# A change to a kernel

A Trainium2 kernel in Tile. Each change is traced through the code before it is run; then its result is given, and at the end why.

## The inputs

From the reference program:

~~~python
kernel_name = 'mk_seq_postln_d2_jaxref_r4_2f2ebc'
~~~

The reference program's inputs, by name, type and shape:

~~~text
L0_attn_x: float32 [8, 512, 256]
L0_attn_past_kv: float32 [16, 16, 16]
L0_attn_W_qkv: float32 [256, 768]
L0_attn_gn_weight: float32 [16]
L0_attn_gn_bias: float32 [16]
L0_ffn_W_fc: float32 [1024, 256]
L0_ffn_ln_w: float32 [1024]
L0_ffn_ln_b: float32 [1024]
L0_ffn_W_proj: float32 [256, 1024]
L1_attn_Wq: float32 [256, 256]
L1_attn_Wk: float32 [256, 256]
L1_attn_Wv: float32 [256, 256]
L1_attn_lambda_params: float32 [4]
L1_attn_g1: float32 [256]
L1_attn_g2: float32 [16]
L1_attn_g3: float32 [256]
L1_attn_W1: float32 [256, 256]
L1_attn_W2: float32 [256, 256]
L1_ffn_w_router: float32 [256, 8]
L1_ffn_wi: float32 [8, 256, 1024]
L1_ffn_wo: float32 [8, 1024, 256]
~~~

## The kernel

This version passes the check below. Parts that the changes do not touch are left out, as marked.

~~~python
import bisect
import heapq
from contextlib import ExitStack
import numpy as np
import concourse.bass as bass
import concourse.tile as tile
from concourse import mybir
from concourse._compat import with_exitstack
F32 = mybir.dt.float32
F32R = mybir.dt.float32r
I32 = mybir.dt.int32
AF = mybir.ActivationFunctionType
ALU = mybir.AluOpType
AX = mybir.AxisListType
PSUM = bass.MemoryType.PSUM
DRAM = bass.MemoryType.DRAM
P = 128
B, S, D = 8, 512, 256
NC = S // P
NK = D // P
H, HD = 16, 16
FF = 1024
NF = FF // P
E = 8
G = 2
NT = B * S // P
CAP = 160
TT = NT // G
TG = TT * P
NE2 = E // 2
NSLOT = NE2 * 3 * P
NJ = NSLOT // P
COLS = [P, P, 2 * CAP - 2 * P]
LN_EPS = 1e-5
RMS_EPS = float(np.finfo(np.float32).eps)
LAMBDA_INIT = 0.8 - 0.6 * float(np.exp(-0.3 * 0))
QK_SCALE = 1.0 / float(np.sqrt(D // 2))
PAST_SCALE = float(H * HD)
KEY_MIN = -87.33654
def _constants():
    gamma = 1.0 - 2.0 ** (-5.0 - np.arange(H, dtype=np.float64))
    i = np.arange(P)
    hp = i // HD
    heads2 = np.stack([hp, hp + 8], 1)
    other = heads2[(i + P // 2) % P]
    begin = np.arange(E) // 2 * 3 * P + np.arange(E) % 2 * CAP
    tabs = {
        "ident": np.eye(P),
        "triu": i[:, None] <= i[None, :],
        "ones": np.ones((P, P)),
        "qdec": gamma[heads2][:, :, None] ** i[None, None, :],
        "qinv": gamma[heads2][:, :, None] ** -i.astype(np.float64)[None, None, :],
        "gdec": gamma[other] ** P,
        "blockg": (hp[:, None] % 4 == hp[None, :64])[:, None, :] * (gamma[other] ** P)[:, :, None],
        "headsel": heads2[:, :, None] == np.arange(H)[None, None, :],
        "parity": np.stack([hp % 2 == 0, hp % 2 == 1], 1),
        "second": np.stack([i % HD >= HD // 2, i % HD < HD // 2], 1),
        "tokmask": (i[:, None] % 8 == i[None, :] % 8) * QK_SCALE,
        "iotam": np.tile(np.arange(E) - E, (P, 1)),
        "base": np.tile((begin + P - 1) / P, (P, 1)),
        "limit": np.tile(begin + P - 1 + CAP, (P, 1)),
        "foursel": (i[:, None] % 32 == np.arange(2 * NJ)[None, :]),
        "iota": np.tile(i, (P, 1)),
        "tokid": np.arange(TT)[None, :] * P + i[:, None] + 1,
    }
    at, n = {}, 0
    for k, v in tabs.items():
        w = v.size // P
        at[k] = (n, n + w)
        n += w
    flat = np.concatenate([np.asarray(v, np.float32).reshape(P, -1) for v in tabs.values()], 1)
    return np.ascontiguousarray(flat), at
@with_exitstack
def tile_layers(ctx: ExitStack, tc: tile.TileContext, ins, out, at):
    nc = tc.nc
    x_d = ins["L0_attn_x"]
    cpool = ctx.enter_context(tc.tile_pool(name="const", bufs=1))
    dram = ctx.enter_context(tc.tile_pool(name="dram", bufs=1, space=DRAM))
    psum = ctx.enter_context(tc.tile_pool(name="psum", bufs=2, space=PSUM))
    def bc(ap, axis, n):
        shape = list(ap.shape)
        return ap.unsqueeze(axis).to_broadcast(shape[:axis] + [n] + shape[axis:])
    first = cpool.tile([P, P], F32, name="cst_ident")
    nc.sync.dma_start(out=first, in_=ins["constants"][:, at["ident"][0] : at["ident"][1]])
    n_const = max(b for _, b in at.values())
    cst = cpool.tile([P, n_const - P], F32, name="cst")
    def table(k, *dims):
        if k == "ident":
            return first
        v = cst[:, at[k][0] - P : at[k][1] - P]
        if len(dims) == 1:
            return v.rearrange("p (a b) -> p a b", a=dims[0])
        return v
# ... lines 94 to 97 left out
    iotam, base, limit = table("iotam"), table("base"), table("limit")
    iota, tokid, second = table("iota"), table("tokid"), table("second")
    mhalf = cpool.tile([P, 1], F32, name="mhalf")
    nc.vector.memset(mhalf, -0.5)
    x3_d = [dram.tile([TG + P, D], F32, name=f"x3_d{g}") for g in range(G)]
    y_d = [dram.tile([TG + P, D], F32, name=f"y_d{g}") for g in range(G)]
    qk_d = [dram.tile([2 * D, S], F32, name=f"qk_d{i}") for i in range(2)]
    v_d = [dram.tile([P, S * D // P], F32, name=f"v_d{i}") for i in range(2)]
    def rows_of(d, b):
        g, r = divmod(b * S, TG)
        return d[g][r : r + S, :].rearrange("(c p) d -> p c d", p=P)
    ACT, DVE, POOL, SP, GELU, EXP, DVS, POOLD = range(8)
    TABLE = 1.3
    OVERLAP = {ACT: 0.1, DVE: 0.08, POOL: 0.03, SP: 0.0}
    HOP, HOP_PE = 0.05, 0.2
    PE_OUT = 0.141
    HELD = 1e9
    LAND = 1.9
    V, A, GP, T = nc.vector, nc.scalar, nc.gpsimd, nc.tensor
    M4, AQ = 4, 10
    NVZ, XH = 2, 2
    HH = 2
    SCM = 8
    XB, TB, EX, B8 = 4, 3, 5, 2
    EW = 3
    class Plan:
# ... lines 124 to 130 left out
        loaded = None
        landed = 0.0
        free = {
            k: [(0.0, i) for i in range(n)] for k, n in dict(
# ... lines 135 to 143 left out
    def claim(tag, n=1):
        got = sorted(Plan.free[tag])
        assert len(got) >= n, tag
        Plan.free[tag] = got[n:]
        Plan.claims.setdefault((Plan.stream, tag), []).extend(got[:n])
        return got[n - 1][0]
    def claimed(tag):
        if not Plan.claims.get((Plan.stream, tag)):
            claim(tag)
        return Plan.claims[Plan.stream, tag].pop(0)
    def slot_tile(pool, tag, shape, name, dtype=F32):
        t, i = claimed(tag)
        new = pool.tile(shape, dtype, tag=f"{tag}_{i}", bufs=1, name=name)
        Plan.slot_of[id(new)] = new, tag, i, t
        return new
    def give(held, t):
        _, tag, i, _ = Plan.slot_of.pop(id(held))
        Plan.free[tag].append((t, i))
    def op(engine, cost, t, fn, *args, use=None, drop=None, bank=None, **kw):
        if engine in (GELU, EXP):
            cost += 0.0 if engine == Plan.loaded else TABLE
            engine, Plan.loaded = ACT, engine
        users = [engine]
        if engine in (DVS, POOL):
            users.append("port")
        engine = users[0] = {DVS: DVE, POOLD: POOL}.get(engine, engine)
        t = max(t + HOP, Plan.flushed)
        if use is not None:
            t = max(t, Plan.slot_of[id(use)][3] + HOP)
        length = max(cost - OVERLAP[engine], 0.05)
        found = False
        while not found:
            found = True
            for user in users:
                for a, b in Plan.busy[user]:
                    if t + length <= a:
                        break
                    if b > t:
                        t, found = b, False
        for user in users:
            bisect.insort(Plan.busy[user], (t, t + length))
            while Plan.busy[user][0][1] < Plan.t - 30.0:
                Plan.busy[user].pop(0)
        Plan.count += 1
        heapq.heappush(Plan.events, (t, Plan.count, lambda: fn(*args, **kw)))
        t += cost
        if drop is not None:
            give(drop, t)
        if bank is not None:
            release(bank, t)
        return t
    def flush(t):
        Plan.flushed = max(t, Plan.flushed)
        while Plan.events and Plan.events[0][0] < t:
            heapq.heappop(Plan.events)[2]()
    def pe(cost):
        start = max(Plan.now, Plan.t)
        if start - Plan.now > 1.5:
            Plan.slow = start + (1.5 if start - Plan.now < 3.0 else 8.0)
        cost += min(max(Plan.slow - start, 0.0) / 2, cost)
        Plan.now = Plan.t = start + cost
        return Plan.now + PE_OUT
    def bank(name):
        i = Plan.banks.index(min(Plan.banks))
        assert Plan.banks[i] < HELD, name
        ps = psum.tile([P, 512], F32, tag=f"bank{i}", bufs=1, name=name)
        Plan.bank_of[id(ps)] = ps, i
        Plan.banks[i] = HELD
        return ps
    def release(ps, t):
        Plan.banks[Plan.bank_of.pop(id(ps))[1]] = t
    def need(t, n=1):
        while True:
            r = max(t + HOP_PE, sorted(Plan.banks)[n - 1] + HOP if n else 0.0)
            yield "pe", r if r < HELD else Plan.t + 0.5
            if not n or sorted(Plan.banks)[n - 1] <= Plan.t + 1e-6:
                return
    def need_scores(t, n):
        yield from need(t, n=n)
        while len(Plan.free["scm"]) < 4:
            yield "pe", Plan.t + 0.3
            yield from need(t, n=n)
    def hold(tag):
        while not Plan.free[tag] or min(Plan.free[tag])[0] > Plan.t:
            yield "pe", max(min(Plan.free[tag], default=(0.0, 0))[0], Plan.t + 0.3)
        claim(tag)
    def hold_later(tag):
        while not Plan.free[tag] or min(Plan.free[tag])[0] > Plan.t:
            yield later(max(min(Plan.free[tag], default=(0.0, 0))[0], Plan.t + 0.3))
        claim(tag)
    def later(t):
        return "other", t
# ... lines 236 to 286 left out
    def power(n):
        return {1: 0.54, 2: 0.68}.get(n, 1.02)
    def rsqrt(dst, src, scale, eps, t, bank=None):
        t = op(
            DVE if bank else DVS, 0.17, t, V.tensor_scalar, dst, src, scale, eps, ALU.mult, ALU.add,
            bank=bank,
        )
        return op(
            POOL, power(dst.shape[-1]), t,
            GP.tensor_tensor, dst, dst, mhalf.to_broadcast(list(dst.shape)), ALU.pow,
        )
    def rsqrt_wide(pool, dst, src, scale, eps):
        shape = list(dst.shape)
        v = pool.tile(shape, F32, tag="nw_v", name="nw_v")
        t = pool.tile(shape, F32, tag="nw_t", name="nw_t")
        nc.vector.tensor_scalar(v, src, scale, eps, ALU.mult, ALU.add)
        nc.vector.tensor_scalar(
            dst.bitcast(I32), v.bitcast(I32), -0.5, float(0x5F3759DF), ALU.mult, ALU.add
        )
        for _ in range(3):
            nc.vector.tensor_tensor(t, dst, dst, ALU.mult)
            nc.vector.scalar_tensor_tensor(t, t, -0.5, v, ALU.mult, ALU.mult)
            nc.vector.scalar_tensor_tensor(dst, t, 1.5, dst, ALU.add, ALU.mult)
    def transposed(dst, src, t, view=lambda ps: ps, cost=0.44, copy=0.59):
        done = 0.0
        for k in range(NK):
            yield from need(t)
            ps = bank("tp")
            for c in range(NC):
                T.transpose(ps[:, c * P : (c + 1) * P], src[:, c, k * P : (k + 1) * P], ident)
            e = op(ACT, copy, pe(cost), A.copy, dst[:, k], view(ps), bank=ps)
            done = max(done, e)
        return done
# ... lines 320 to 324 left out
        def stats(c):
            nc.vector.bn_stats(st[:, c, :], src[:, c, :])
            nc.vector.bn_aggr(mv[:, c, :], st[:, c, :])
        for c in range(NC):
            t = op(DVE, 0.61, ts[c], stats, c, use=ln)
        ready = t = rsqrt(rs, mv[:, :, 1], 1.0, LN_EPS, t)
# ... lines 331 to 352 left out
    NJK = 2 * TT
    chosen = {}
    def choose(b, pool):
        g, t0 = divmod(b * NC, TT)
        if t0 == 0:
            table = pool.tile([P, E * (1 + NJK) + NJK], F32, tag="chosen", bufs=G, name=f"chosen_{g}")
            M = table[:, : E * (1 + NJK)].rearrange("p (e j) -> p e j", e=E)
# ... lines 360 to 366 left out
        def shift():
            nc.vector.tensor_reduce(one, key, AX.X, ALU.max)
            nc.vector.tensor_tensor(key, key, bc(one, 2, E), ALU.subtract)
            nc.vector.tensor_scalar(key, key, KEY_MIN, None, ALU.max)
        def first_choice():
            nc.vector.scalar_tensor_tensor(
                tmp, key, 0.0, bc(iotam, 1, NC), ALU.is_equal, ALU.mult
            )
        def choice(k):
            j0 = 1 + k * TT + t0
            Mk = M[:, :, j0 : j0 + NC].rearrange("p e t -> p t e")
            nc.vector.tensor_reduce(one, tmp, AX.X, ALU.min)
            nc.vector.tensor_tensor(Mk, bc(iotam, 1, NC), bc(one, 2, E), ALU.is_equal)
            if k == 0:
                nc.vector.scalar_tensor_tensor(key2, Mk, -1e4, key, ALU.mult, ALU.add)
                nc.vector.tensor_reduce(two, key2, AX.X, ALU.max)
                nc.vector.tensor_tensor(tmp, key2, bc(two, 2, E), ALU.is_equal)
                nc.vector.tensor_tensor(tmp, tmp, bc(iotam, 1, NC), ALU.mult)
        def norm():
            nc.vector.tensor_reduce(rec, ex, AX.X, ALU.add)
            nc.vector.reciprocal(rec, rec)
            nc.vector.tensor_tensor(ex, ex, bc(rec, 2, E), ALU.mult)
        def gate_of(k):
            j0 = 1 + k * TT + t0
            Mk = M[:, :, j0 : j0 + NC].rearrange("p e t -> p t e")
            nc.vector.tensor_tensor(tmp, Mk, ex, ALU.mult)
            nc.vector.tensor_reduce(gate[:, j0 - 1 : j0 - 1 + NC], tmp, AX.X, ALU.add)
# ... lines 394 to 403 left out
    def route(g, pool):
# ... lines 405 to 407 left out
        N = E * NJK
# ... lines 409 to 415 left out
        def starts():
            nc.gpsimd.memset(start, 1.0)
            nc.gpsimd.memset(start.rearrange("p (e j) -> p e j", e=E)[:, :, 0], 0.0)
# ... lines 419 to 425 left out
        def slots():
            nc.vector.tensor_tensor(f3, p3, bc(limit, 2, NJK), ALU.is_le)
            nc.vector.tensor_tensor(f3, f3, M[:, :, 1:], ALU.mult)
            nc.vector.tensor_tensor(full, full, place, ALU.mult)
        def parts():
            nc.vector.tensor_reduce(slot, full.rearrange("p (e j) -> p j e", e=E), AX.X, ALU.add)
            nc.vector.tensor_copy(ints[:, 0], slot)
            nc.vector.tensor_scalar(ints[:, 1], ints[:, 0], 127, None, ALU.bitwise_and)
            nc.vector.tensor_scalar(ints[:, 0], ints[:, 0], 7, None, ALU.logical_shift_right)
            nc.vector.tensor_copy(hi, ints[:, 0])
            nc.vector.tensor_copy(lo, ints[:, 1])
# ... lines 437 to 457 left out
        def build(r, t):
            return op(
                DVS, 0.69, t, V.tensor_tensor,
                lo_hot[r % 2], bc(iota, 1, 4), bc(lo[:, r * 4 : r * 4 + 4], 2, P), ALU.is_equal,
            )
# ... lines 463 to 485 left out
        gates[g] = cpool.tile([P, NJ], F32, name=f"sgate_{g}")
        srcs[g] = cpool.tile([P, NJ], I32, name=f"srci_{g}")
        def sources():
            nc.vector.tensor_scalar(emp, src, 0.0, float(TG), ALU.is_equal, ALU.mult)
            nc.vector.tensor_scalar(row0, src, 0.0, tokid[:, 0:1], ALU.is_equal, ALU.mult)
            if g == G - 1:
                nc.vector.memset(emp[:, :3], 0.0)
            nc.vector.tensor_tensor(emp, emp, row0, ALU.add)
            nc.vector.scalar_tensor_tensor(srcs[g], src, -1.0, emp, ALU.add, ALU.add)
# ... lines 495 to 502 left out
    with ExitStack() as stages:
        ET = mybir.EngineType
# ... lines 505 to 507 left out
        wts = stages.enter_context(tc.tile_pool(name="wts", bufs=1))
        wk = stages.enter_context(tc.tile_pool(name="wk", bufs=1))
        ffn_stack, ret_stack = ExitStack(), ExitStack()
        fb = ffn_stack.enter_context(tc.tile_pool(name="fb", bufs=1, side="right"))
        ab = ret_stack.enter_context(tc.tile_pool(name="ab", bufs=1))
        wqkv = ab.tile([P, NK, 3 * D], F32, name="wqkv")
        xhs = {}
        HT = S // 2
        def dma(t, out, in_, cost=0.4):
            return op(SP, cost, t, nc.sync.dma_start, out=out, in_=in_) + LAND
        def rows_x(b):
            return x_d[b].rearrange("(c p) d -> p c d", p=P)
        def fetch_half(i):
            b, half = divmod(i, 2)
            xhs[i] = slot_tile(ab, "xh", [P, NC // 2, D], f"xh_{i}")
            return dma(Plan.t, xhs[i], rows_x(b)[:, 2 * half : 2 * half + 2], cost=1.2)
# ... lines 524 to 526 left out
        past = ab.tile([P, 2, HD], F32, name="past")
        dma(0.0, past, ins["L0_attn_past_kv"].rearrange("(m h) d e -> (h d) m e", m=2))
        gn = ab.tile([P, 2, H], F32, name="gn")
        states = [ab.tile([P, 2, 2, 64], F32, name=f"state_{i}") for i in range(2)]
        gnp = ab.tile([P, 2, 2], F32, name="gnp")
        gnt = ab.tile([P, 2, H], F32, name="gnt")
        vzs = [ab.tile([P, 2, H // 2, 48], F32, name=f"vz_{i}") for i in range(NVZ)]
# ... lines 534 to 548 left out
        def prepare_gn():
            for j in range(2):
                nc.vector.tensor_tensor(gnt, bc(gn[:, j, :], 1, 2), headsel, ALU.mult)
                nc.vector.tensor_reduce(gnp[:, j, :], gnt, AX.X, ALU.add)
        op(DVS, 2.0, 10.5, prepare_past)
        op(DVS, 0.85, 40.0, prepare_gn)
        fcT = fb.tile([P, NK, FF], F32R, name="fcT")
        prT = fb.tile([P, NF, D + 2], F32R, name="prT")
        prbias = fb.tile([P, D], F32, name="prbias")
        prsum = fb.tile([P, D], F32, name="prsum")
        lnf = fb.tile([P, 3, NF], F32, name="lnf")
        lnwb = fb.tile([P, 2, NF], F32, name="lnwb")
        def threshold(name, parts, ts):
            tot = fb.tile([P, len(parts)], F32, name=f"{name}_t")
# ... lines 563 to 573 left out
            half = fb.tile([P, 2], F32, name=f"{name}_h")
            def halves():
                nc.vector.tensor_scalar(
                    half[:, 1:2], ps[:, 0:1], 1.0 / (FF * D), 1e-6, ALU.mult, ALU.add
                )
                nc.vector.tensor_scalar(half[:, 0:1], half[:, 1:2], 0.5, None, ALU.mult)
                nc.vector.tensor_scalar(half[:, 1:2], half[:, 1:2], -0.5, None, ALU.mult)
            return half, op(DVE, 0.5, pe(0.5), halves, bank=ps)
        def ternary(qs, ws, half, t):
            ends = []
            for q, w in zip(qs, ws):
                e = op(DVS, 0.36, t, V.tensor_scalar, q, w, half[:, 1:2], None, ALU.is_lt)
                ends.append(op(
                    DVS, 0.64, e, V.scalar_tensor_tensor, q, w, half[:, 0:1], q, ALU.is_gt,
                    ALU.subtract,
                ))
            return ends
        def prepare_ffn():
            big = fb.tile([P, 2, FF * D // P], F32, tag="big", bufs=1, name="prepare")
# ... lines 593 to 601 left out
            def half_row(x, i):
                return x[:, i // 2, i % 2 * 512 : (i % 2 + 1) * 512]
            for i in fours:
                dma(0.0, half_row(w_pr, i), half_row(pr_rows, i))
            def vectors():
                for j, k in enumerate(("L0_ffn_ln_w", "L0_ffn_ln_b")):
                    with nc.allow_non_contiguous_dma(reason="a vector of 1024, once"):
                        nc.sync.dma_start(
                            out=lnwb[:, j, :], in_=ins[k].rearrange("(n p) -> p n", p=P)
                        )
# ... lines 612 to 671 left out
            for j, (to, name) in enumerate(((prsum, "pr_sum"), (prbias, "pr_bias"))):
                acc = bank(name)
                for f in range(NF):
# ... lines 675 to 677 left out
                    )
                e = op(ACT, 0.4, pe(3.5), A.copy, to, acc[:, :D], bank=acc)
                yield from need(0.0)
            t = max(w, e)
# ... lines 682 to 684 left out
        l1T = wts.tile([P, NK, len(l1w), D], F32, name="l1T")
        g1 = wts.tile([P, NK], F32, name="g1")
        g2b = wts.tile([P, D], F32, name="g2b")
        g3b = wts.tile([P, D], F32, name="g3b")
        lamv = wts.tile([P, 1], F32, name="lamv")
        router = wts.tile([P, NK, 32], F32, name="router")
        lamq = wts.tile([P, 1], F32, name="lamq")
        vts = [wts.tile([P, 16 * NC * HD + HD], F32, name=f"vt_{i}") for i in range(2)]
        def prepare_l1():
            for i in range(2):
                op(POOL, 0.1, Plan.t, GP.memset, vts[i][:, 16 * NC * HD :], 0.0)
            zrow = slot_tile(wk, "ex", [P, D], "zrow")
            t = op(DVE, 0.2, Plan.t, V.memset, zrow, 0.0, use=zrow)
# ... lines 698 to 700 left out
            give(zrow, t + 4.0)
            t0 = Plan.t
            def vector():
                with nc.allow_non_contiguous_dma(reason="a vector of 256, once"):
                    nc.sync.dma_start(out=g1, in_=ins["L1_attn_g1"].rearrange("(n p) -> p n", p=P))
            op(SP, 0.0, t0, vector)
            dma(t0, g3b, ins["L1_attn_g3"].partition_broadcast(P))
            g2 = wts.tile([P, HD], F32, name="g2")
            dma(t0, g2, ins["L1_attn_g2"].partition_broadcast(P))
            lp = wts.tile([P, 4], F32, name="lp")
            dma(t0, lp, ins["L1_attn_lambda_params"].partition_broadcast(P))
            le = wts.tile([P, 2], F32, name="le")
            lv = lp.rearrange("p (a b) -> p a b", b=2)
            t = op(POOL, 0.3, t0, GP.memset, router, 0.0)
            dma(
                t, router[:, :, :E], ins["L1_ffn_w_router"].rearrange("(k p) e -> p k e", p=P)
            )
            ready = t0 + 9.0
            op(
                DVE, 0.4, ready, V.tensor_scalar, g2b.rearrange("p (h d) -> p h d", d=HD),
                bc(g2, 1, H), 1.0 - LAMBDA_INIT, None, ALU.mult,
            )
            t = op(DVE, 0.2, ready, V.tensor_tensor, le, lv[:, :, 0], lv[:, :, 1], ALU.mult)
            t = op(EXP, 0.2, t, A.activation, le, le, AF.Exp)
            def lam():
                nc.vector.tensor_tensor(lamv, le[:, 1:2], le[:, 0:1], ALU.subtract)
                nc.vector.tensor_scalar(lamv, lamv, LAMBDA_INIT, None, ALU.subtract)
                nc.vector.scalar_tensor_tensor(
                    lamq, second[:, 0:1], lamv, second[:, 1:2], ALU.mult, ALU.add
                )
            op(DVE, 0.4, t, lam)
            for i, k in enumerate(l1w):
                if i:
                    yield from hold("m4")
                w = slot_tile(wk, "m4", [P, NK, D], f"l1w_{i}")
                dma(Plan.t, w, ins[k].rearrange("(m p) c -> p m c", p=P))
                yield from need(max(Plan.t + 6.0, ready))
                ps = bank("l1_tp")
                for kk in range(NK):
                    for m in range(NK):
                        T.transpose(
                            ps[:, (kk * NK + m) * P : (kk * NK + m + 1) * P],
                            w[:, m, kk * P : (kk + 1) * P], ident,
                        )
                t = pe(0.46)
                give(w, t)
                for kk in range(NK):
                    to, got = l1T[:, kk, i, :], ps[:, kk * D : (kk + 1) * D]
                    last = ps if kk == NK - 1 else None
                    if i < 3:
                        e = op(
                            ACT, 0.45, t, A.activation, to, got, AF.Copy, scale=g1[:, kk : kk + 1],
                            bank=last,
                        )
                    else:
                        e = op(ACT, 0.4, t, A.copy, to, got, bank=last)
            yield later(e)
            return e
        rTs, x1s, zs, x2s, aps = {}, {}, {}, {}, {}
        def load_x(i):
            t = Plan.t + (4.0 if i == 0 else 22.0 if i < 4 else 5.0)
            if i > 0:
                t = max(t, fetch_half(i))
            yield later(t)
            return t
        def chunks(ap):
            return ap.rearrange("p (c t) -> p c t", t=P)
        def masked(name, ps, mask, t):
            got, done = [], t
            for i in range(4):
                sm = slot_tile(wk, "scm", [P, 4, P], f"{name}_{i}")
# ... lines 772 to 784 left out
        def stage_a0(i):
# ... lines 786 to 798 left out
            give(xh, Plan.now)
            q, qd, kT, qb = (
                slot_tile(ab, "aq", [P, 2, HT], f"{n}_{i}") for n in ("q", "qd", "kT", "qb")
            )
            at_vz = claimed("vz")[1]
            vz = vzs[at_vz]
            Plan.slot_of[i, "vz"] = vz, "vz", at_vz, 0.0
            def spread_table(table):
                return bc(table, 2, 2)
            def split_chunks(ap):
                return ap.rearrange("p m (c t) -> p m c t", t=P)
            for which in range(2):
                yield from need(turned)
                ps = bank("qk_ps")
                for m in range(2):
                    for k in range(NK):
                        T.matmul(
                            ps[:, m * HT : (m + 1) * HT],
                            wqkv[:, k, which * D + m * P : which * D + (m + 1) * P],
                            xT[:, k, :], start=(k == 0), stop=(k == NK - 1),
                        )
                pv = ps.rearrange("p (m t) -> p m t", m=2)
                t = pe(1.73)
                if which == 0:
                    e = op(ACT, 0.59, t, A.copy, q, pv, bank=ps)
                    qe = op(
                        POOL, 1.28, e, GP.tensor_tensor, split_chunks(qd), split_chunks(q),
                        spread_table(qdec), ALU.mult,
                    )
                    lower, upper = slice(64), slice(64, P)
                    kept = dma(e, qb[upper], q[upper])
                    qs = max(kept, dma(max(qe, kept - LAND), q[upper], qd[lower]))
                    qs = max(qs, dma(qe, qb[lower], qd[upper]))
                else:
                    ke = op(
                        DVE, 0.68, t, V.tensor_tensor, split_chunks(kT), split_chunks(pv),
                        spread_table(qinv), ALU.mult, bank=ps,
                    )
            yield from need(turned)
# ... lines 838 to 844 left out
            ve = op(
                ACT, 0.6, pe(1.73), A.copy,
                vz.rearrange("p c g (j e) -> p (c g) j e", e=HD)[:, :, 0::2, :],
                ps.rearrange("p (g j e) -> p g j e", j=2, e=HD), bank=ps,
            )
            give(xT, Plan.now)
            halves[i] = q, qd, kT, vz, qb, qs, qe, max(qe, ke), ve
            yield later(max(qe, ke, ve))
            return max(qe, ke, ve)
        def stage_a1(b):
            kd, qz = {}, {}
            def ready(half):
                while 2 * b + half not in halves:
                    yield later(Plan.t + 0.3)
                return halves[2 * b + half]
            def pad_q(c, t):
                qd, at_ = halves[2 * b + c // 2][1], c % 2 * P
                qz[c] = slot_tile(ab, "qz", [P, 2, 2, P], f"qz_{b}_{c}")
                for j in range(2):
                    e = op(
                        ACT, 0.5, t, A.activation, qz[c][:, :, j, :], qd[:, :, at_ : at_ + P],
                        AF.Copy, scale=parity[:, j : j + 1], use=qz[c],
                    )
                return e
            st = wk.tile([P, NC, 6], F32, tag="gn_st", bufs=4, name=f"gn_st_{b}")
# ... lines 870 to 872 left out
            def scores(c, t):
# ... lines 874 to 892 left out
                if c < NC - 1:
                    kd[c] = ab.tile([P, D], F32, tag="kd", bufs=2, name=f"kd_{b}_{c}")
# ... lines 895 to 900 left out
            for c in range(NC):
# ... lines 902 to 918 left out
                for m in range(2):
                    for i, both in enumerate((q, qb)):
# ... lines 921 to 923 left out
                        else:
                            rows = slice(64 * i, 64 * i + 64)
                            lhsT, rhs = states[0][rows, m, i, :], both[rows, m, cs]
                        T.matmul(
# ... lines 928 to 939 left out
                if c < NC - 1:
                    ps = bank("st_ps")
                    for m in range(2):
                        for i in range(2):
                            T.matmul(
                                ps[64 * i : 64 * i + 64, m * 64 : m * 64 + 64],
                                kd[c][:, m * P + 64 * (1 - i) : m * P + 64 * (2 - i)],
                                vz[:, c % 2].rearrange("p g (j e) -> p g j e", e=HD)[
                                    :, m * 4 + 2 * (1 - i) : m * 4 + 2 * (2 - i), 0::2, :
                                ],
                                start=True, stop=True,
                            )
                t = pe(1.85 if c < NC - 1 else 1.5)
                for sm in scm:
                    give(sm, t)
                e1 = op(
                    ACT, 0.37, t, A.copy, q[:, :, cs], acc[:, :D].rearrange("p (m t) -> p m t", m=2)
                )
                e2 = op(DVE, 0.42, t, V.bn_stats, st[:, c, :], acc[:, :D])
                release(acc, max(e1, e2))
                done = padded
                if c < NC - 1:
                    new = states[(c + 1) % 2]
                    at_ps = ps[:, :P].rearrange("p (m e) -> p m e", m=2)
                    if c == 0:
                        for i in range(2):
                            rows = slice(64 * i, 64 * i + 64)
                            e = op(
                                DVE, 0.3, t, V.tensor_tensor, new[rows, :, 1 - i, :], at_ps[rows],
                                blockg[rows], ALU.mult, bank=ps if i == 1 else None,
                            )
                    else:
                        fresh = ab.tile([P, 2, 64], F32, tag="fresh", bufs=2, name=f"fresh_{b}_{c}")
                        e = op(
                            DVE, 0.3, t, V.tensor_tensor, fresh, at_ps, blockg, ALU.mult, bank=ps
                        )
                        def decayed(new=new, old=state[0], fresh=fresh):
                            for m in range(2):
                                for i in range(2):
                                    rows = slice(64 * i, 64 * i + 64)
                                    made = nc.vector.scalar_tensor_tensor(
                                        new[rows, m, 1 - i, :], old[rows, m, 1 - i, :],
                                        gdec[rows, m : m + 1], fresh[rows, m, :], ALU.mult, ALU.add,
                                    )
                            return made
                        e = op(DVS, 0.7, e, decayed)
                    state = new, e
                if c % 2 == 1:
                    give(qd, t)
                    give(kT, t)
                    give(qb, t)
                    Plan.free["vz"].append((t, Plan.slot_of.pop((2 * b + c // 2, "vz"))[2]))
            done = max(e1, e2)
# ... lines 993 to 995 left out
        def stage_a2(b):
            rT, st, ready = rTs.pop(b)
            yield from hold("x")
            x_sb = slot_tile(wk, "x", [P, NC, D], f"x_{b}")
            landed = dma(Plan.t, x_sb, rows_x(b), cost=2.4) + 0.5
            mv = wk.tile([P, 2], F32, tag="gn_mv", name=f"gn_mv_{b}")
            gs = wk.tile([P, 3], F32, tag="gn_s", name=f"gn_s_{b}")
            t = op(DVE, 0.26, ready, V.bn_aggr, mv, st)
            yield from need(t)
            ps = bank("gn_ps")
            T.matmul(ps[:, 0:1], ones, mv[:, 0:1], start=True, stop=True)
            def spread():
                nc.vector.tensor_tensor(gs[:, 1:2], mv[:, 0:1], gs[:, 0:1], ALU.add)
                nc.vector.scalar_tensor_tensor(
                    gs[:, 1:2], gs[:, 1:2], gs[:, 1:2], mv[:, 1:2], ALU.mult, ALU.add
                )
# ... lines 1012 to 1020 left out
            ga = wk.tile([P, 2, 2], F32, tag="gn_a", name=f"gn_a_{b}")
            def affine():
                nc.vector.tensor_scalar(ga[:, 0, :], gnp[:, 0, :], gs[:, 2:3], None, ALU.mult)
                nc.vector.scalar_tensor_tensor(
                    ga[:, 1, :], ga[:, 0, :], gs[:, 0:1], gnp[:, 1, :], ALU.mult, ALU.add
                )
# ... lines 1027 to 1062 left out
        def stage_b(b):
            x1 = x1s.pop(b)
            st = wk.tile([P, 3, NC], F32, tag="f_st", bufs=2, name=f"f_st_{b}")
            ends = []
            for half in range(2):
# ... lines 1068 to 1087 left out
                hs = fb.tile([P, 2, NF, HT], F32R, tag="big", bufs=1, name=f"fT_{b}_{half}")
                sq = fb.tile([P, HT], F32, tag="fsq", bufs=1, name=f"fsq_{b}_{half}")
# ... lines 1090 to 1161 left out
                def spread(nmu=nmu, var=var, rs=rs, ps=ps):
                    nc.vector.tensor_tensor(rs, nmu, nmu, ALU.mult)
                    nc.vector.scalar_tensor_tensor(
                        var, ps[:, :2], 1.0 / FF, rs, ALU.mult, ALU.subtract
                    )
                    nc.vector.tensor_scalar(var, var, 0.0, LN_EPS, ALU.max, ALU.add)
# ... lines 1168 to 1182 left out
        def stage_bn(b):
# ... lines 1184 to 1186 left out
            rs1 = wk.tile([P, NC], F32, tag="rms1", bufs=2, name=f"rms1_{b}")
            def squares():
                nc.vector.tensor_tensor(rs1, rs, rs, ALU.mult)
                nc.vector.tensor_tensor(rs1, rs1, mv[:, :, 1], ALU.mult)
# ... lines 1191 to 1197 left out
        def stage_c1(b):
# ... lines 1199 to 1201 left out
            for c in range(NC):
# ... lines 1203 to 1205 left out
                )
            ready = yield from transposed(
                x2T.rearrange("p k (a t b) -> p k a b t", t=8, b=2), x2n, t,
                lambda ps: ps.rearrange("p (a b t) -> p a b t", b=2, t=8), copy=0.64,
            )
            ends = []
            for which in (1, 0):
                for m in range(NK):
                    yield from need(ready)
                    ps = bank("qk_ps")
                    for k in range(NK):
                        T.matmul(
                            ps, l1T[:, k, which, m * P : (m + 1) * P], x2T[:, k, :],
                            start=(k == 0), stop=(k == NK - 1),
                        )
                    ex, qk = (slot_tile(wk, "ex", [P, S], f"{n}_{b}_{which}_{m}") for n in ("ex", "qk"))
                    t = pe(1.73)
                    e1 = op(ACT, 0.6, t, A.activation, ex, ps, AF.Relu, scale=-1.0, use=ex)
                    e2 = op(ACT, 0.6, t, A.activation, qk, ps, AF.Relu, use=qk)
                    release(ps, max(e1, e2))
                    e1 = op(EXP, 0.63, e1, A.activation, ex, ex, AF.Exp, scale=-1.0)
                    t = op(
                        DVS, 0.69, max(e1, e2), V.scalar_tensor_tensor, qk, ex, -1.0, qk, ALU.add,
                        ALU.add, drop=ex,
                    )
                    if which == 0:
                        t = op(ACT, 0.72, t, A.activation, qk, qk, AF.Copy, scale=lamq)
                    t = dma(
                        t, qk_d[b % 2][which * D + m * P : which * D + (m + 1) * P, :], qk, cost=1.2
                    )
                    give(qk, t)
                    ends.append(t)
            v = x2n.rearrange("p c d -> p (c d)").rearrange("p (h g d) -> p g h d", h=H, g=4)
            for half in range(2):
                yield from need(ready)
                ps = bank("v_ps")
                for g in range(2):
                    at_ = slice(half * S // 2 + g, (half + 1) * S // 2, 2)
                    for k in range(NK):
                        T.matmul(
# ... lines 1246 to 1248 left out
                t = op(
                    ACT, 0.65, pe(1.73), A.copy, v[:, 2 * half : 2 * half + 2],
                    ps.rearrange("p (g h d) -> p g h d", g=2, d=HD), bank=ps,
                )
            v = x2n.rearrange("p c d -> p (c d)").rearrange("p (h n) -> p h n", h=H)
            to = v_d[b % 2].rearrange("(h t) (q n) -> t q h n", t=8, q=16)
            e = max(dma(t, to[i], v[i::8], cost=0.4) for i in range(8))
            ends.append(e)
            give(x2n, e)
            give(x2T, Plan.now)
            written[b] = max(ends)
            yield later(max(ends))
            return max(ends)
        def stage_hd(b):
            heads[b] = []
            at_vt = claimed("vt")[1]
            vt = vts[at_vt]
            Plan.slot_of[b, "vt"] = vt, "vt", at_vt, 0.0
            kT = qk_d[b % 2][D:].rearrange("(h d) (c r a u) -> c r a d h u", d=HD, r=4, a=2, u=16)
            qT = qk_d[b % 2][:D].rearrange("(h d) (c r u) -> c r d h u", d=HD, r=4, u=32)
            for c in range(NC):
                if c > 0:
                    yield from hold_later("hh")
                hh = slot_tile(wk, "hh", [P, 4 * D], f"hh_{b}_{c}")
                kh = hh[:, : 2 * D].rearrange("p (a h u) -> p a h u", a=2, u=16)
                qh = hh[:, 2 * D :].rearrange("p (h u) -> p h u", u=32)
                t = Plan.t
                for r in range(4):
                    rows = slice(32 * r, 32 * r + HD)
                    for a in range(2):
                        t = max(t, dma(Plan.t, kh[rows, a], kT[c, r, a], cost=0.3))
                    t = max(t, dma(Plan.t, qh[rows], qT[c, r], cost=0.3))
                heads[b].append((hh, t))
                if c == 0:
                    vts_of[b] = vt, dma(t - LAND, vt[:, : 16 * NC * HD], v_d[b % 2], cost=1.5)
            yield later(Plan.t)
            return Plan.t
        def stage_ca(b):
            ap = slot_tile(wk, "b8", [P, NC, H, 32], f"ap_{b}")
            def scores(c):
                while b not in heads or len(heads[b]) <= c:
                    yield later(Plan.t + 0.3)
                hh, landed = heads[b][c]
                yield from need_scores(landed, 4)
                sc = [bank(f"hs_{b}_{c}_{r}") for r in range(4)]
                qh = hh[:, 2 * D :].rearrange("p (h u) -> p h u", u=32)
                for g in range(4):
                    a, z = divmod(g, 2)
                    for r in range(4):
                        rows = slice(32 * r, 32 * r + HD)
                        T.matmul(
                            sc[r][:, g * P : (g + 1) * P], hh[rows, a * D + z : (a + 1) * D : 2],
                            qh[rows, :, 16 * a + z : 16 * a + 16 : 2], start=True, stop=True,
                        )
                t = pe(1.17)
                give(hh, t)
                return masked(f"hm_{b}_{c}", sc, tokmask, t)
            def values(c, scm, t):
                while b not in vts_of:
                    yield later(Plan.t + 0.3)
                vt, landed = vts_of[b]
                yield from need(max(t, landed))
                acc = bank("at_ps")
# ... lines 1312 to 1344 left out
        def stage_c2(b):
# ... lines 1346 to 1350 left out
            hs = wk.tile([P, NC * H], F32, tag="hs", name=f"hs_{b}")
            ss = wk.tile([P, NC * H], F32, tag="hss", name=f"hss_{b}")
# ... lines 1353 to 1361 left out
            rs = wk.tile([P, NC], F32, tag="rms3_ss", name="rms3_ss")
# ... lines 1363 to 1432 left out
            logits[b] = wk.tile([P, NC, E], F32, tag="logits", bufs=B, name=f"logits_{b}")
# ... lines 1434 to 1442 left out
        def open_experts(k):
            (ret_stack, ffn_stack)[k].close()
            pools[k] = stages.enter_context(
                tc.tile_pool(name=f"mo{k}", bufs=1, side=("left", "right")[k], reuse_waits="tile")
            )
            yield later(Plan.t)
            return Plan.t
# ... lines 1450 to 1452 left out
        def load_expert(i):
# ... lines 1454 to 1467 left out
            else:
                k = claimed("w")[1]
                pool = pools[0 if k < 2 else 1]
                wi = pool.tile([P, NK, FF], F32, tag=f"wi{k}", bufs=1, name=f"wi_{i}")
                landed = dma(t, wi, ins["L1_ffn_wi"][e].rearrange("(k p) f -> p k f", p=P), cost=5.0)
                wo = pool.tile([P, NF, D], F32, tag=f"wo{k}", bufs=1, name=f"wo_{i}")
# ... lines 1474 to 1613 left out
        def meet():
            g = G - 1
            token = pools[0].tile([P, 3], F32, tag="tail_token", name="tail_token")
            row = pools[0].tile([P, 3], I32, tag="tail_row", name="tail_row")
            def rows():
                nc.vector.tensor_copy(token, srcs[g][:, :3])
                nc.vector.tensor_scalar(row, srcs[g][:, :3], g * TG, None, ALU.add)
# ... lines 1621 to 1667 left out
        def finish_last():
            y, (_, row) = tail["y"], tail["same"]
            written = []
            between = pools[0].tile([P, 1], F32, tag="tail_gap", name="tail_gap")
            rows = out.rearrange("b s d -> (b s) d")
            st = pools[0].tile([P, 3, 6], F32, tag="tail_st", name="tail_st")
            mv = pools[0].tile([P, 3, 2], F32, tag="tail_mv", name="tail_mv")
            rs = pools[0].tile([P, 3], F32, tag="tail_rs", name="tail_rs")
            zs = [y[:n, j, :] for j, n in enumerate(COLS)]
            def stats(j, n):
                nc.vector.bn_stats(st[:n, j], zs[j])
                nc.vector.bn_aggr(mv[:n, j], st[:n, j])
                return nc.vector.tensor_scalar(
                    rs[:n, j : j + 1], mv[:n, j, 1:2], 1.0, LN_EPS, ALU.mult, ALU.add
                )
            def put(j, n):
# ... lines 1684 to 1688 left out
                for store in stored:
                    tc.add_manual_dep(
# ... lines 1691 to 1733 left out
            def store():
                stored.append(
                    nc.sync.dma_start(out=out[b].rearrange("(c p) d -> p c d", p=P), in_=z)
                )
# ... lines 1738 to 1742 left out
        def after(*keys):
            return [k for k in keys if k[1] >= 0 and (k[0] != "p" or k[1] < 2)]
# ... lines 1745 to 1838 left out
        def due(key):
            if key[0] == "a0":
                return lead["a0"] + key[1] / 2
            return lead[key[0]] + key[1] if key[0] in lead else last[key[0]]
        interleave(list(streams.values()), due)
_INS = [
# ... lines 1845 to 1850 left out
def kernel(**inputs):
# ... lines 1852 to 1854 left out
    constants, at = _constants()
    arrays, ins = {}, {}
    for name, a in [(n, inputs[n]) for n in _INS] + [("constants", constants)]:
        a = np.ascontiguousarray(a)
        arrays[f"in_{name}"] = a
        ins[name] = nc.dram_tensor(
            f"in_{name}", a.shape, mybir.dt.from_np(a.dtype), kind="ExternalInput"
        ).ap()
    out = nc.dram_tensor("out_0", (B, S, D), F32, kind="ExternalOutput").ap()
# ... lines 1864 to 1868 left out
~~~

## The check

Each version is built for the chip and then run in the instruction-level simulator with its race detector on. The run must end, and the outputs must be finite and agree with the reference within bounds. A version can fail by a data race, a semaphore race, a deadlock, NaN or inf, wrong values, a read of memory that it has not written, or a refusal by the build. The simulator fills memory that was never written with NaN and refuses most reads of bytes that still belong to an earlier tile. Tile gives a tile its slot at its first write; tiles of one tag take their slots in the order in which the code first writes them, while other ready work may be reordered; a deadlock over slots is found when the kernel is built. The race detector takes semaphore waits and drains, with what follows from them, as order. Queue order serves between TensorE's matmuls and transposes, except in the row-tile case below; on another engine it does not order a compute instruction's write after an earlier compute instruction's read, whatever the distance. It also counts as data races, when nothing orders them, two engines on one PSUM bank and 32-partition quadrant, reads included; two matmuls from different row tiles of one tiling mode into one bank and quadrant; and two Pool instructions in which different Q7 cores both read or both write the same 16 partitions, the cores being counted from each operand's start partition. A wait on an engine's compute instruction covers its earlier compute instructions. Most reads of SBUF or PSUM bytes last written under another tensor's name are refused, padding included.

## Change 1, to the kernel above

~~~diff
--- before.py
+++ after.py
@@ -54,7 +54,7 @@
         "blockg": (hp[:, None] % 4 == hp[None, :64])[:, None, :] * (gamma[other] ** P)[:, :, None],
         "headsel": heads2[:, :, None] == np.arange(H)[None, None, :],
         "parity": np.stack([hp % 2 == 0, hp % 2 == 1], 1),
-        "second": np.stack([i % HD >= HD // 2, i % HD < HD // 2], 1),
+        "second": np.stack([i >= P // 2, i < P // 2], 1),
         "tokmask": (i[:, None] % 8 == i[None, :] % 8) * QK_SCALE,
         "iotam": np.tile(np.arange(E) - E, (P, 1)),
         "base": np.tile((begin + P - 1) / P, (P, 1)),
@@ -101,7 +101,8 @@
     nc.vector.memset(mhalf, -0.5)
     x3_d = [dram.tile([TG + P, D], F32, name=f"x3_d{g}") for g in range(G)]
     y_d = [dram.tile([TG + P, D], F32, name=f"y_d{g}") for g in range(G)]
-    qk_d = [dram.tile([2 * D, S], F32, name=f"qk_d{i}") for i in range(2)]
+    q_d = [dram.tile([2 * D, S], F32, name=f"q_d{i}") for i in range(2)]
+    k_d = [dram.tile([2 * D, S], F32, name=f"k_d{i}") for i in range(2)]
     v_d = [dram.tile([P, S * D // P], F32, name=f"v_d{i}") for i in range(2)]
     def rows_of(d, b):
         g, r = divmod(b * S, TG)
@@ -746,6 +747,9 @@
                 give(w, t)
                 for kk in range(NK):
                     to, got = l1T[:, kk, i, :], ps[:, kk * D : (kk + 1) * D]
+                    if i < 2:
+                        to = to.rearrange("p (m d h) -> p m h d", m=2, d=HD)
+                        got = got.rearrange("p (m h d) -> p m h d", m=2, d=HD)
                     last = ps if kk == NK - 1 else None
                     if i < 3:
                         e = op(
@@ -826,9 +830,9 @@
                         spread_table(qdec), ALU.mult,
                     )
                     lower, upper = slice(64), slice(64, P)
-                    kept = dma(e, qb[upper], q[upper])
-                    qs = max(kept, dma(max(qe, kept - LAND), q[upper], qd[lower]))
-                    qs = max(qs, dma(qe, qb[lower], qd[upper]))
+                    kept = dma(e, qb[upper], q[upper], cost=0.5)
+                    qs = max(kept, dma(max(qe, kept - LAND), q[upper], qd[lower], cost=0.5))
+                    qs = max(qs, dma(qe, qb[lower], qd[upper], cost=0.5))
                 else:
                     ke = op(
                         DVE, 0.68, t, V.tensor_tensor, split_chunks(kT), split_chunks(pv),
@@ -949,7 +953,7 @@
                                 ],
                                 start=True, stop=True,
                             )
-                t = pe(1.85 if c < NC - 1 else 1.5)
+                t = pe(1.95 if c < NC - 1 else 1.55)
                 for sm in scm:
                     give(sm, t)
                 e1 = op(
@@ -982,7 +986,7 @@
                                         gdec[rows, m : m + 1], fresh[rows, m, :], ALU.mult, ALU.add,
                                     )
                             return made
-                        e = op(DVS, 0.7, e, decayed)
+                        e = op(DVS, 1.18, e, decayed)
                     state = new, e
                 if c % 2 == 1:
                     give(qd, t)
@@ -1230,9 +1234,17 @@
                     )
                     if which == 0:
                         t = op(ACT, 0.72, t, A.activation, qk, qk, AF.Copy, scale=lamq)
-                    t = dma(
-                        t, qk_d[b % 2][which * D + m * P : which * D + (m + 1) * P, :], qk, cost=1.2
-                    )
+                    if which == 0:
+                        to = q_d[b % 2].rearrange("y n -> (y n)").rearrange(
+                            "(m x p u) -> m p x u", m=2, x=16, u=32
+                        )
+                        t = dma(t, to[m, :P], qk.rearrange("p (x u) -> p x u", u=32), cost=2.0)
+                    else:
+                        to = k_d[b % 2].rearrange("y n -> (y n)").rearrange(
+                            "(a m x p u) -> a m p x u", a=2, m=2, x=16, u=16
+                        )
+                        got = qk.rearrange("p (x a u) -> a p x u", a=2, u=16)
+                        t = max(dma(t, to[a, m, :P], got[a], cost=2.0) for a in range(2))
                     give(qk, t)
                     ends.append(t)
             v = x2n.rearrange("p c d -> p (c d)").rearrange("p (h g d) -> p g h d", h=H, g=4)
@@ -1252,7 +1264,7 @@
                 )
             v = x2n.rearrange("p c d -> p (c d)").rearrange("p (h n) -> p h n", h=H)
             to = v_d[b % 2].rearrange("(h t) (q n) -> t q h n", t=8, q=16)
-            e = max(dma(t, to[i], v[i::8], cost=0.4) for i in range(8))
+            e = max(dma(t, to[i], v[i::8], cost=0.62) for i in range(8))
             ends.append(e)
             give(x2n, e)
             give(x2T, Plan.now)
@@ -1264,20 +1276,16 @@
             at_vt = claimed("vt")[1]
             vt = vts[at_vt]
             Plan.slot_of[b, "vt"] = vt, "vt", at_vt, 0.0
-            kT = qk_d[b % 2][D:].rearrange("(h d) (c r a u) -> c r a d h u", d=HD, r=4, a=2, u=16)
-            qT = qk_d[b % 2][:D].rearrange("(h d) (c r u) -> c r d h u", d=HD, r=4, u=32)
+            kT = k_d[b % 2].rearrange("y n -> (y n)").rearrange("(w c y n) -> c y w n", w=4, y=P, n=P)
+            qT = q_d[b % 2].rearrange("y n -> (y n)").rearrange("(m c y n) -> c y m n", m=2, y=P, n=D)
             for c in range(NC):
                 if c > 0:
                     yield from hold_later("hh")
                 hh = slot_tile(wk, "hh", [P, 4 * D], f"hh_{b}_{c}")
-                kh = hh[:, : 2 * D].rearrange("p (a h u) -> p a h u", a=2, u=16)
-                qh = hh[:, 2 * D :].rearrange("p (h u) -> p h u", u=32)
-                t = Plan.t
-                for r in range(4):
-                    rows = slice(32 * r, 32 * r + HD)
-                    for a in range(2):
-                        t = max(t, dma(Plan.t, kh[rows, a], kT[c, r, a], cost=0.3))
-                    t = max(t, dma(Plan.t, qh[rows], qT[c, r], cost=0.3))
+                t = dma(Plan.t, hh[:, : 2 * D].rearrange("p (w n) -> p w n", w=4), kT[c], cost=0.9)
+                t = max(
+                    t, dma(Plan.t, hh[:, 2 * D :].rearrange("p (m n) -> p m n", m=2), qT[c], cost=0.8)
+                )
                 heads[b].append((hh, t))
                 if c == 0:
                     vts_of[b] = vt, dma(t - LAND, vt[:, : 16 * NC * HD], v_d[b % 2], cost=1.5)
~~~

### Trace

1. Hunks in order.
- `"second"`: column 0 becomes `i >= 64` and column 1 becomes `i < 64`. It feeds `lamq`.
- `qk_d` is replaced by `q_d` and `k_d`, DRAM tiles of `[512, 512]` fp32, 262144 elements each, two of each.
- `prepare_l1`: for `i < 2`, the columns of `l1T[:, kk, i, :]` are written in order (m d h) from PSUM order (m h d).
- `stage_a0`: DMA cost estimates only.
- `stage_a1`: the `pe` cost and the `decayed` cost only.
- `stage_c1`: the stores of `qk` go to new views of `q_d` and `k_d`.
- `stage_c1`: the cost of the `v_d` stores.
- `stage_hd`: twelve 16-partition loads per `hh` become two 128-partition loads.

2. Weight permutation. `(m d h)` with m=2 and d=16 over 256 columns gives h=8. Source column m·128 + h·16 + d goes to column m·128 + d·8 + h. Both views have shape [128, 2, 8, 16], with partitions on dim 0 alone and three free dims. Every column is written exactly once by ScalarE, which reads PSUM. The matmul takes `l1T[:, k, which, m * P : (m + 1) * P]` as stationary, so partition p of `qk` is now d·8 + h, for head 8m + h. The l1w list is left out. `which` in (1, 0) indexes i = 0 and 1, which are the two permuted matrices.

3. `lamq`. The old column 0 selected d ≥ 8, with p = h·16 + d. With p = d·8 + h, d ≥ 8 holds exactly when p ≥ 64, which is the new `i >= P // 2`. The scale therefore lands on the same features. Among the printed lines only `lam()` reads `second`.

4. q stores. `"(m x p u) -> m p x u"` with m=2, x=16, u=32 gives p = 262144 / 1024 = 256. The address is m·131072 + x·8192 + p·32 + u. `to[m, :P]` writes only p < 128, so in each x block of 8192 elements the offsets 0..4095 are written and 4096..8191 are not. The column of `qk` is x·32 + u, and the old view `(c r u)` makes x = 4c + r.

5. q loads. `"(m c y n) -> c y m n"` with m=2, y=128, n=256 gives c=4. The address is m·131072 + c·32768 + y·256 + n. One c spans four x blocks, and y·256 over a block of 8192 gives 32 values of y per block, so y = 32r + y'. Within a block the offset is y'·256 + n = p·32 + u, so p = 8y' + n // 32.
- For y' < 16, d = y', h = n // 32 and u = n % 32. Partition 32r + d holds columns (m, h, u), which matches `"p (h u) -> p h u", u=32` with head 8m + h, as `scores` expects.
- For y' in 16..31, p lies in 128..255, the half that step 4 leaves unwritten.

6. Does the load touch that half? `qT[c]` is taken whole, [128, 2, 256], into all 128 partitions of `hh`.
- b=0, c=0, y=16, m=0 reads elements 4096..4351 of `q_d[0]`. The stores cover 0..4095 for x=0 and resume at 8192 for x=1.
- For c=2, y=48 reads 65536 + 12288 = 77824, which is x=9 at offset 4096, also unwritten.
- For c=3, y=127, m=1 reads 261888..262143, which is in bounds but corresponds to p = 248..255.

The old loads filled only `slice(32 * r, 32 * r + HD)` from a `qk_d` whose 512 rows were all written (`which * D + m * P`).

7. k stores and loads. `(a m x p u)` with 2·2·16·16 = 1024 gives p = 256 again. The address is a·131072 + m·65536 + x·4096 + p·16 + u, written for p < 128. The load view `(w c y n)` with w=4, y=128, n=128 gives c=4 and address w·65536 + c·16384 + y·128 + n, so w = 2a + m. Each x block holds 32 values of y, and p = 8y' + n // 16. The `hh` column is a·256 + m·128 + h·16 + u, the same as the old `(a h u)` layout. For b=0, c=0, w=0, y=16 the load reads elements 2048..2175 of `k_d[0]`, where x=0 wrote only 0..2047. This load is traced before the q load.

8. Who else writes the upper halves? `q_d` and `k_d` are new names. The diff contains every line that can mention them: the allocation, the stores restricted by `:P`, and the loads. No zero fill is added. The `zrow` lines are partly left out, but they are unchanged and cannot name these tensors. Half of each load's source is thus never written under that name, in either parity of `b % 2`.

9. Does the unwritten data reach arithmetic? `scores` reads `hh[rows, ...]` and `qh[rows, ...]` with `rows = slice(32 * r, 32 * r + HD)`, 16 partitions each, so partitions 16..31 of each quadrant are never a matmul operand. A NaN fill copied there would stay idle and the outputs would match the reference. The fault is the DMA read itself, which the check lists as a read of memory the kernel has not written. The printed text does not state whether that refusal is applied to a DRAM-source DMA whose result goes unused.

10. Source operand of the k store. `qk.rearrange("p (x a u) -> a p x u")` puts a first, but `got[a]` removes that dim. What remains is [128 partitions, 16 with step 32, 16], with the partition on dim 0 as the Trainium skill's "DMA: Bandwidth & Descriptors" requires for an SBUF-side pattern. Runs are 64 bytes, 2048 descriptors over 16 engines, far below 65,535 per engine. The two DMAs for a=0 and a=1 write disjoint addresses, and each destination element is named once.

11. Ordering. `dma` queues its instruction as a `Plan` event at a planned time, so a load must be traced after its stores. `written[b] = max(ends)` still includes every store, through `max(...)` over a. `give(qk, t)` uses the later of the two. The stream dependencies that start `stage_hd` are left out and unchanged. Tile derives the waits from the tile access history of `q_d`, `k_d` and `hh`. The removed twelve loads carried only such generated waits, and the two new loads get their own.

12. Cost hunks. These shift planned times only. `kept - LAND` still places the write to `q[upper]` after the read into `qb[upper]` in trace order. `decayed` at 1.18 delays `state`'s ready time, which is later and so no less safe. SBUF and PSUM shapes are unchanged, and DRAM grows by 2 MiB.

13. Weighing. The layouts agree at both ends (steps 2 to 7), so wrong values are not expected. The one printed fault occurs on every schedule: the first `kT[0]` load for b=0 reads `k_d[0]` from element 2048, which nothing writes, and `qT[0]` does the same in `q_d[0]`. The data never feeds a matmul, so a pass remains possible if the simulator only copies its NaN fill. A NaN report on the way is a lesser possibility. The forecast is a stop at that load as a read of unwritten memory.

Verdict before the run: it reads memory that it has not written, or goes out of bounds (chance of passing: 42 in 100).

### Result

The version produced NaN or inf.

~~~text
NonfiniteError: k_d0_74 has 32768 nan elements, 50%
~~~

## Trying a fix

Steps 7 and 8 found it: `kT[0]` takes 128 × 4 × 128 = 65536 elements of `k_d[0]`, and the 32768 with y' in 16..31, exactly 50%, were never stored. `q_d` has the same hole. Zeroing both upper halves once keeps the wide loads.

~~~diff
--- before.py
+++ after.py
@@ -759,4 +759,22 @@
                     else:
                         e = op(ACT, 0.4, t, A.copy, to, got, bank=last)
+            zpad = slot_tile(wk, "ex", [P, S], "zpad")
+            t = op(DVE, 0.6, Plan.t, V.memset, zpad, 0.0, use=zpad)
+            zends = []
+            for i in range(2):
+                zq = q_d[i].rearrange("y n -> (y n)").rearrange(
+                    "(m x p u) -> m p x u", m=2, x=16, u=32
+                )
+                zk = k_d[i].rearrange("y n -> (y n)").rearrange(
+                    "(w x p u) -> w p x u", w=4, x=16, u=16
+                )
+                for m in range(2):
+                    zends.append(dma(t, zq[m, P:], zpad.rearrange("p (x u) -> p x u", u=32)))
+                for m in range(4):
+                    zends.append(
+                        dma(t, zk[m, P:], zpad[:, :D].rearrange("p (x u) -> p x u", u=16))
+                    )
+            give(zpad, max(zends))
+            e = max(e, max(zends))
             yield later(e)
             return e
~~~

Four `q_d` and eight `k_d` fills write exactly the p ≥ 128 halves of both parities, so each wide load reads only written data and stays finite. Returning their landing in `e` should place them before the loads. The risks are the shifted `Plan` schedule, a left-out stage that assumes fixed DMA times, and an `ex` slot being unavailable. These weigh less than the closed fault, since `zpad` returns to the plan without an intervening yield. Chance of passing: 83 in 100.

The patched version passed the check.

The run confirms that finite values in both upper halves let the wide loads pass; no run tested the `q_d` fills alone. The fill only quiets the check: matmuls read the same rows as before (the patched version was not run on a chip). It keeps both loads and costs twelve DMAs, a temporary `ex` slot and a later `e`. The message does not give the index in `kT[0]`, since the count fits each of the four loads, and the claim that `e` orders fills before loads rests on left-out lines.

## Why change 1 failed

The deciding rule comes from the message: NaN in the source of a DMA stops the run even though nothing uses it. The count fits one load's source, not the whole tile of 262144 elements, half of which would be 131072. The earlier kernel was protected because it loaded from `qk_d`, whose 512 rows were all stored. By the code only the checker objects (on a chip: not run).

The trace in hindsight. The forecast was right on cause and place: step 7 found the unwritten half and traced that load before the q load, and step 8 showed that no other line writes it. The numbers of steps 4 to 7 recount correctly. Step 13 misjudged the form of the stop: "A NaN report on the way is a lesser possibility", whereas the run ended with exactly that report. This settles step 9's doubt: the load is stopped although its data goes unused, and it is stopped for NaN rather than refused as unwritten. Step 11 rested on left-out stream dependencies, and step 2 on the left-out l1w list. The patched version's pass bears out the address arithmetic and agrees with steps 2 to 7 on the layouts.

To carry over. When a load from a scratch tile is widened or merged, compare the addresses that it reads with those that the stores write. To pass this check, padding that was never written must stay outside the load or be given finite values first, even if no instruction uses it.
